# A change to a kernel

A Trainium2 kernel in raw Bass. Each change is traced through the code before it is run; then its result is given, and at the end why.

## The inputs

From the reference program:

~~~python
kernel_name = 'mk_decoder_postln_d1_seqx_r8_a140e9'
~~~

The reference program's inputs, by name, type and shape:

~~~text
x: float32 [32, 100, 128]
ctx_1024: float32 [32, 1444, 128]
L0_attn_W_r: float32 [128, 128]
L0_attn_b_r: float32 [128]
L0_attn_W_k: float32 [128, 128]
L0_attn_b_k: float32 [128]
L0_attn_W_v: float32 [128, 128]
L0_attn_b_v: float32 [128]
L0_attn_W_g: float32 [128, 128]
L0_attn_b_g: float32 [128]
L0_attn_W_o: float32 [128, 128]
L0_attn_b_o: float32 [128]
L0_attn_decay: float32 [16, 1, 1]
L0_attn_eta: float32 [16, 1, 1]
L0_attn_time_mix_r: float32 [1, 1, 128]
L0_attn_time_mix_k: float32 [1, 1, 128]
L0_attn_time_mix_v: float32 [1, 1, 128]
L0_attn_time_mix_g: float32 [1, 1, 128]
L0_attn_gn_weight: float32 [128]
L0_attn_gn_bias: float32 [128]
L0_xattn_Wq: float32 [128, 128]
L0_xattn_bq: float32 [128]
L0_xattn_Wk: float32 [128, 128]
L0_xattn_bk: float32 [128]
L0_xattn_Wv: float32 [128, 128]
L0_xattn_bv: float32 [128]
L0_xattn_Wo: float32 [128, 128]
L0_xattn_bo: float32 [128]
L0_ffn_gate_w: float32 [8, 128]
L0_ffn_gate_b: float32 [8]
L0_ffn_w1: float32 [8, 128, 128]
L0_ffn_b1: float32 [8, 128]
L0_ffn_w2: float32 [8, 128, 128]
L0_ffn_b2: float32 [8, 128]
L0_ffn_w3: float32 [8, 128, 128]
L0_ffn_b3: float32 [8, 128]
~~~

## The kernel

This version passes the check below. Parts that the changes do not touch are left out, as marked.

~~~python
from contextlib import ExitStack
import concourse.bass as bass
from concourse import mybir
F32 = mybir.dt.float32
BF16 = mybir.dt.bfloat16
U32 = mybir.dt.uint32
ALU = mybir.AluOpType
ACT = mybir.ActivationFunctionType
AX = mybir.AxisListType
RMAX = bass.bass_isa.ReduceOp.max
B, T, C = 32, 100, 128
H, D = 16, 8
S = 1444
E, TOPK = 8, 2
G = 4
NG = B // G
GT = G * T
Q4 = 4
NQ = H // Q4
KT = (S + 127) // 128
LAST = S - (KT - 1) * 128
PAIRS = H // 2
SLOTS = 6
K_PART = (0, 0, 0, 1, 1, 2)
Q_PART = (0, 1, 2, 0, 1, 0)
ROWS = SLOTS * 16
UNITS = 2
UC = 4 * 2 * T
KPC = (482, 482, 480)
MAXN = (D ** 0.5) * 2.0
def rows_of(t):
    return LAST if t == KT - 1 else 128
def build(nc, xT, xn, ctxT, Wrkvg, brkvg, mix, WoT, vec_c, bias_t, dec_in, eta_in,
          Wq, Wk, Wv, Wxo, gate_wT, gate_b, w1, w2, w3, b12, b3, ident_in, iota_in, out):
    with ExitStack() as ctx:
        def sb(name, shape, dt=F32):
            return ctx.enter_context(nc.sbuf_tensor(name, shape, dt))
        def sem(name):
            return ctx.enter_context(nc.semaphore(name))
        rkv_d = nc.dram_tensor("rkv_d", (B, T, 3 * C), F32).ap()
        wkv_d = nc.dram_tensor("wkv_d", (B, T, C), F32).ap()
        qparts_d = nc.dram_tensor("qparts_d", (3, C, B * T), BF16).ap()
        kparts_d = nc.dram_tensor("kparts_d", (2, 3, C, S), BF16).ap()
# ... lines 44 to 65 left out
        arena = sb("arena", [128, 38000])
        def view(off, n, shape=None, dt=F32, rows=128, **dims):
            v = arena[0:rows, off:off + n]
            if dt != F32:
                v = v.bitcast(dt)
            return v
        at = [0]
        def carve(n):
            o = at[0]
            at[0] += n
            assert at[0] <= 38000, at[0]
            return o
# ... lines 78 to 135 left out
        ps = ctx.enter_context(nc.psum_tensor("ps", [128, 8, 512], F32))
# ... lines 137 to 140 left out
        xg_in = [sem(f"xg_in{i}") for i in range(2)]
        proj_done = sem("proj_done")
        bias_done = sem("bias_done")
        sig_done = sem("sig_done")
        gated = sem("gated")
        rkv_out = sem("rkv_out")
        rkv_in = sem("rkv_in")
        sq_done = sem("sq_done")
# ... lines 149 to 159 left out
        pe_c = sem("pe_c")
        dve_c = sem("dve_c")
        qpart_ready = sem("qpart_ready")
        q_out = sem("q_out")
        ctx_in = [sem(f"ctx_in{i}") for i in range(2)]
        kproj_done = sem("kproj_done")
        kpart_ready = sem("kpart_ready")
        kpart_out = sem("kpart_out")
        kst_in = [sem(f"kst_in{i}") for i in range(2)]
        kproj_read = sem("kproj_read")
# ... lines 170 to 183 left out
        attn_T = sem("attn_T")
        attnT_ready = sem("attnT_ready")
        xo_done = sem("xo_done")
        y_ready = sem("y_ready")
        pe3 = sem("pe3")
        dve3 = sem("dve3")
        act3 = sem("act3")
        h2_used = sem("h2_used")
        out_done = sem("out_done")
        D3, A3, P3 = 3 + E, 1 + 2 * E, 2 + 3 * E
        out_ready = sem("out_ready")
        waits_passed = sem("waits_passed")
        ch3 = sem("ch3")
        var3 = sem("var3")
        std3 = sem("std3")
        block = ctx.enter_context(nc.Block())
        NCONST = 19
        def passed(eng):
            eng.sem_inc(waits_passed, 1)
        def chained(eng, sm, base):
            n = [0]
            def link(ins):
                n[0] += 1
                ins.then_inc(sm, 1)
                eng.wait_ge(sm, base + n[0])
            return link, n
        N_PRE, N_STEP = 9, 13
        CH_STEP = N_PRE
        CH_NORM = CH_STEP + T * N_STEP
        @block.sync
        def _(sp):
            for dst, src in ((ident, ident_in), (iota, iota_in), (wrkvg, Wrkvg), (b_rkvg, brkvg), (mix_s, mix),
                             (wo_s, WoT), (vecc, vec_c), (bias_s, bias_t), (dec, dec_in),
                             (eta, eta_in), (wq_s, Wq), (wk_s, Wk), (wv_s, Wv), (wxo_s, Wxo), (gw_s, gate_wT),
                             (gb_s, gate_b)):
                sp.dma_start(dst[:], src).then_inc(consts_in, 16)
            sp.wait_ge(xg_zero, 1)
            with sp.Fori(0, NG // 2) as gg:
                for u in range(2):
                    g = gg * 2 + u
                    sp.wait_ge(proj_done, g)
                    passed(sp)
                    sp.dma_start(xg[u][:, :, 1:T + 1], xT[:, bass.ds(g * G, G), :]).then_inc(xg_in[u], 16)
                    sp.wait_ge(gated, g + 1)
                    passed(sp)
                    sp.dma_start(rkv_d[bass.ds(g * G, G)].rearrange("b t n -> t b n"),
                                 nat[u][:, :, 0:3 * C]).then_inc(rkv_out, 16)
            sp.wait_ge(rkv_out, 16 * NG)
            for w in range(3):
                for q in range(NQ):
                    sp.dma_start(rkv[32 * q:32 * q + 32, :, 32 * w:32 * w + 32],
                                 rkv_d[:, :, w * C + 32 * q:w * C + 32 * q + 32]).then_inc(rkv_in, 16)
            sp.wait_ge(wkv_ready, 1)
            for q in range(NQ):
                sp.dma_start(wkv_d[:, :, 32 * q:32 * q + 32], wkv[32 * q:32 * q + 32, :, :]).then_inc(wkv_out, 16)
            sp.wait_ge(wkv_out, 16 * NQ)
            with sp.Fori(0, NG // 2) as gg:
                for u in range(2):
                    g = gg * 2 + u
                    sp.wait_ge(qpart_ready, g)
                    passed(sp)
                    sp.dma_start(natw[u][:, :, :], wkv_d[bass.ds(g * G, G)].rearrange("b t n -> t b n")
                                 ).then_inc(natw_in[u], 16)
                    sp.dma_start(xin[u][:, :, :], xn[bass.ds(g * G, G)].rearrange("b t n -> t b n")
                                 ).then_inc(natw_in[u], 16)
                    sp.wait_ge(qpart_ready, g + 1)
                    passed(sp)
                    sp.dma_start(qparts_d[:, :, bass.ds(g * GT, GT)].rearrange("s c n -> c s n"),
                                 qpart[:, :, :]).then_inc(q_out, 16)
                    sp.wait_ge(q_out, 16 * (g + 1))
                    passed(sp)
            def prep(b, u, first):
                if not first:
                    sp.wait_ge(v_ready, b - 1)
                    passed(sp)
                sp.dma_start(ctx_s[u][:, :], ctxT[bass.ds(b, 1)].rearrange("o c n -> (o c) n")
                             ).then_inc(ctx_in[u], 16)
                sp.wait_ge(kpart_ready, b + 1)
                passed(sp)
                sp.dma_start(kparts_d[u].rearrange("s c n -> c s n"), kpart[0][:, :, :]).then_inc(kpart_out, 16)
                sp.wait_ge(kpart_out, 16 * (b + 1))
                passed(sp)
                if not first:
                    sp.wait_ge(pv_done, (b - 1) * KT * UNITS)
                    passed(sp)
                for s in range(SLOTS):
                    sp.dma_start(kst[u][16 * s:16 * s + 16, :, :],
                                 kparts_d[u, K_PART[s]].rearrange("(h p) n -> p h n", p=16)).then_inc(kst_in[u], 16)
                    for e in range(2):
                        sp.dma_start(qst[u][16 * s + 8 * e:16 * s + 8 * e + 8, :, e, :],
                                     qparts_d[Q_PART[s], :, bass.ds(b * T, T)].rearrange(
                                         "(h e p) n -> e p h n", e=2, p=8)[e]).then_inc(kst_in[u], 16)
            sp.wait_ge(xg_zero, 2)
            prep(0, 0, True)
            prep(1, 1, True)
            with sp.Fori(1, B // 2) as i:
                prep(2 * i, 0, False)
                prep(2 * i + 1, 1, False)
            sp.wait_ge(y_ready, B)
            for dst, src in zip(wexp, (w1, w2, w3)):
                sp.dma_start(dst[:, :, :], src.rearrange("e d o -> d e o")).then_inc(experts_in, 16)
            sp.dma_start(b12_s[:, :, :], b12).then_inc(experts_in, 16)
            sp.dma_start(b3_s[:, :, :], b3).then_inc(experts_in, 16)
            with sp.Fori(0, NG // 2) as gg:
                for u in range(2):
                    g = gg * 2 + u
                    sp.wait_ge(out_ready, g + 1)
                    passed(sp)
                    sp.dma_start(out[bass.ds(g * G, G)].rearrange("b t n -> t b n"), fin[u][:, :, :]
                                 ).then_inc(out_done, 16)
            sp.wait_ge(out_done, 16 * NG)
        @block.tensor
        def _(pe):
            pe.wait_ge(mixed_w, 2)
            with pe.Fori(0, NG // 2) as gg:
                for u in range(2):
                    g = gg * 2 + u
                    pe.wait_ge(xg_in[u], 16 * (gg + 1))
                    pe.wait_ge(bias_done, g)
                    for b in range(G):
                        o = ps[0:T, 4 * u + b, :]
                        nc.tensor.matmul(o, xg[u][:, b, 1:T + 1], w_now[:, :, :], start=True, stop=False)
                        last = nc.tensor.matmul(o, xg[u][:, b, 0:T], w_prev[:, :, :], start=False, stop=True)
                    last.then_inc(proj_done, 1)
            with pe.Fori(0, NG // 2) as gg:
                for u in range(2):
                    g = gg * 2 + u
                    pe.wait_ge(natw_in[u], 32 * (gg + 1))
                    pe.wait_ge(dve_c, g * 4)
                    for b in range(G):
                        last = nc.tensor.transpose(ps[:, 0, b * T:(b + 1) * T], natw[u][:, b, :], ident[0:T, 0:T])
                    last.then_inc(pe_c, 1)
                    pe.wait_ge(dve_c, g * 4 + 1)
                    for b in range(G):
                        last = nc.tensor.matmul(ps[0:T, 1, b * C:(b + 1) * C], attT[:, b * T:(b + 1) * T], wo_s[:],
                                                start=True, stop=True)
                    last.then_inc(pe_c, 1)
                    pe.wait_ge(dve_c, g * 4 + 2)
                    for b in range(G):
                        last = nc.tensor.transpose(ps[:, 2, b * T:(b + 1) * T], osum[:, b, :], ident[0:T, 0:T])
                    last.then_inc(pe_c, 1)
                    pe.wait_ge(dve_c, g * 4 + 3)
                    nc.tensor.matmul(ps[:, 3, 0:GT], wq_s[:], x1T[:, :], start=True, stop=True).then_inc(pe_c, 1)
            def prep(b, u):
                pe.wait_ge(ctx_in[u], 16 * ((b - u) // 2 + 1) if isinstance(b, int) else ctx_val(b, u))
                o = 0
                for i, n in enumerate(KPC):
                    last = nc.tensor.matmul(ps[:, 5 + i, 0:n], wk_s[:], ctx_s[u][:, o:o + n], start=True, stop=True)
                    o += n
                last.then_inc(kproj_done, 1)
                pe.wait_ge(kproj_read, b + 1)
                for t in range(KT):
                    m = rows_of(t)
                    last = nc.tensor.matmul(ps[0:m, 5 + t // 4, t % 4 * C:(t % 4 + 1) * C],
                                            ctx_s[u][:, t * 128:t * 128 + m], wv_s[:], start=True, stop=True)
                last.then_inc(vproj_done, 1)
                pe.wait_ge(v_ready, b + 1)
            def scores(u, t, un):
                m = rows_of(t)
                slot = un % 2
                for j in range(4):
                    p = (un % UNITS) * 4 + j
                    last = nc.tensor.matmul(ps[0:m, 2 * slot + j // 2, j % 2 * 200:j % 2 * 200 + 200],
                                            kst[u][:, p, t * 128:t * 128 + m], qst[u][:, p, :, :],
                                            start=True, stop=True)
                return last
            def attention(b, u, half):
                pe.wait_ge(kst_in[u], half)
                n0 = b * (KT * UNITS)
                for n in range(KT * UNITS):
                    if n >= 2:
                        pe.wait_ge(score1_read, n0 + n - 1)
                    scores(u, n // 2, n).then_inc(score1, 1)
                pe.wait_ge(score1_read, n0 + KT * UNITS)
                def pv(n):
                    t, un = n // 2, n % 2
                    m = rows_of(t)
                    pe.wait_ge(exp_done, n0 + n + 1)
                    if m < 128:
                        passed(pe)
                    for j in range(4):
                        last = nc.tensor.matmul(ps[32 * j:32 * j + 32, 4, un * 200:un * 200 + 200],
                                                vst[u][0:m, t, un * 4 + j, :],
                                                pexp[un][0:m, j * 200:j * 200 + 200],
                                                start=(t == 0 and un == 0), stop=(t == KT - 1), skip_group_check=True)
                    last.then_inc(pv_done, 1)
# ... lines 370 to 388 left out
            def ctx_val(b, u):
                return 8 * (b - u) + 16
# ... lines 391 to 393 left out
                prep(2 * i + 1, 1)
                attention(2 * i, 0, (i + 1) * per)
                prep(2 * i + 2, 0)
                attention(2 * i + 1, 1, (i + 1) * per)
            prep(B - 1, 1)
            attention(B - 2, 0, B // 2 * per)
            attention(B - 1, 1, B // 2 * per)
            pe.wait_ge(experts_in, 16 * 5)
            with pe.Fori(0, NG) as g:
                pe.wait_ge(dve3, g * D3 + 1)
                for b in range(G):
                    last = nc.tensor.transpose(ps[:, 0, b * T:(b + 1) * T], x2[:, b, :], ident[0:T, 0:T])
                last.then_inc(pe3, 1)
                pe.wait_ge(dve3, g * D3 + 2)
                for b in range(G):
                    last = nc.tensor.matmul(ps[0:T, 1, b * E:(b + 1) * E], x2T[:, b * T:(b + 1) * T], gw_s[:],
                                            start=True, stop=True)
                last.then_inc(pe3, 1)
                for e in range(E):
                    k = e % 2
                    nc.tensor.matmul(ps[:, 2 + k, 0:GT], wexp[0][:, e, :], x2T[:, :], start=True,
                                     stop=True).then_inc(pe3, 1)
                    pe.wait_ge(act3, g * A3 + 2 + 2 * e)
                    nc.tensor.matmul(ps[:, 4 + k, 0:GT], wexp[1][:, e, :], h1[k][:, :], start=True,
                                     stop=True).then_inc(pe3, 1)
                    pe.wait_ge(act3, g * A3 + 3 + 2 * e)
                    if e >= 2:
                        pe.wait_ge(dve3, g * D3 + 3 + e - 1)
                    for b in range(G):
                        last = nc.tensor.matmul(ps[0:T, 6 + k, b * C:(b + 1) * C], h2[k][:, b * T:(b + 1) * T],
                                                wexp[2][:, e, :], start=True, stop=True)
                    last.then_inc(pe3, 1)
        @block.scalar
        def _(act):
            act.wait_ge(consts_in, 16 * 16)
            nc.scalar.activation(dec[:], dec[:], ACT.Sigmoid).then_inc(sig_done, 1)
            nc.scalar.activation(eta[:], eta[:], ACT.Sigmoid).then_inc(sig_done, 1)
            with act.Fori(0, NG // 2) as gg:
                for u in range(2):
                    g = gg * 2 + u
                    act.wait_ge(bias_done, g + 1)
                    act.wait_ge(gated, g)
                    nc.scalar.activation(nat[u][:, :, 0:C], nat[u][:, :, 0:C], ACT.Sigmoid).then_inc(sig_done, 1)
                    nc.scalar.activation(gsig[:, :, :], nat[u][:, :, 3 * C:4 * C], ACT.Sigmoid).then_inc(sig_done, 1)
            act.wait_ge(sq_done, 1)
            nc.scalar.activation(nrm[:, :, :], nrm[:, :, :], ACT.Sqrt).then_inc(sqrt_done, 1)
            with act.Fori(0, T) as t:
                act.wait_ge(step_ss, t + 1)
                nc.scalar.activation(small[:, 8:12], small[:, 4:8], ACT.Sqrt, scale=1.0 / MAXN ** 2
                                     ).then_inc(step_n, 1)
            act.wait_ge(var_ready, 1)
            nc.scalar.activation(small[:, 80:84], small[:, 64:72].rearrange("p (h n) -> p h n", n=2)[:, :, 1],
                                 ACT.Sqrt, bias=eps_s[:]).then_inc(std_ready, 1)
            with act.Fori(0, NG) as g:
                act.wait_ge(var_ready, g + 2)
                nc.scalar.activation(bst[0:T, 40:44], bst[0:T, 32:40].rearrange("p (h n) -> p h n", n=2)[:, :, 1],
                                     ACT.Sqrt, bias=eps_s[0:T]).then_inc(std_ready, 1)
            with act.Fori(0, B) as b:
                for n in range(KT * UNITS):
                    m = rows_of(n // 2)
                    act.wait_ge(dif_ready, b * (KT * UNITS) + n + 1)
                    if n >= 2:
                        act.wait_ge(pv_done, b * (KT * UNITS) + n - 1)
                    nc.scalar.activation(pexp[n % 2][0:m, :], dif[n % 2][0:m, :], ACT.Exp,
                                         scale=float(D) ** -0.5).then_inc(exp_done, 1)
            with act.Fori(0, NG) as g:
                act.wait_ge(var3, 2 * g + 1)
                nc.scalar.activation(sm3[0:T, 40:44], sm3[0:T, 32:40].rearrange("p (h n) -> p h n", n=2)[:, :, 1],
                                     ACT.Sqrt, bias=eps_s[0:T]).then_inc(std3, 1)
                act.wait_ge(dve3, g * D3 + 3)
                nc.scalar.activation(pr[:, :, :], lg[:, :, :], ACT.Exp).then_inc(act3, 1)
                for e in range(E):
                    k = e % 2
                    act.wait_ge(pe3, g * P3 + 3 + 3 * e)
                    nc.scalar.activation(h1[k][:, :], ps[:, 2 + k, 0:GT], ACT.Relu, bias=b12_s[:, 0, e:e + 1]
                                         ).then_inc(act3, 1)
                    act.wait_ge(pe3, g * P3 + 4 + 3 * e)
                    nc.scalar.activation(h2[k][:, :], ps[:, 4 + k, 0:GT], ACT.Relu, bias=b12_s[:, 1, e:e + 1]
                                         ).then_inc(act3, 1)
                act.wait_ge(var3, 2 * g + 2)
                nc.scalar.activation(sm3[0:T, 44:48], sm3[0:T, 32:40].rearrange("p (h n) -> p h n", n=2)[:, :, 1],
                                     ACT.Sqrt, bias=eps_s[0:T]).then_inc(std3, 1)
        @block.gpsimd
        def _(pool):
            with pool.Fori(0, B) as b:
                pool.wait_ge(rmax_ready, b + 1)
                passed(pool)
                nc.gpsimd.partition_all_reduce(amax[:, :], rmax[:, :], 128, RMAX).then_inc(amax_ready, 1)
        @block.vector
        def _(dve):
            V = nc.vector
            link, n = chained(dve, chain, 0)
            for u in range(2):
                link(V.memset(xg[u][:, :, 0:1], 0.0))
            link(V.memset(eps_s[:], 1e-5))
            V.memset(state[:, :], 0.0).then_inc(xg_zero, 1)
            dve.wait_ge(consts_in, 16 * 16)
            link(V.tensor_scalar(mixc_s[:], mix_s[:], -1.0, 1.0, ALU.mult, ALU.add))
            V.tensor_tensor(w_now[:, :, :], wrkvg[:, :, :], mix_s[:].unsqueeze(2).broadcast_to([C, 4, C]),
                            ALU.mult).then_inc(mixed_w, 1)
            V.tensor_tensor(w_prev[:, :, :], wrkvg[:, :, :], mixc_s[:].unsqueeze(2).broadcast_to([C, 4, C]),
                            ALU.mult).then_inc(mixed_w, 1)
            with dve.Fori(0, NG // 2) as gg:
                for u in range(2):
                    g = gg * 2 + u
                    dve.wait_ge(proj_done, g + 1)
                    dve.wait_ge(rkv_out, 16 * g)
                    V.tensor_tensor(nat[u][:, :, :], ps[0:T, 4 * u:4 * u + 4, :],
                                    b_rkvg[:].unsqueeze(1).broadcast_to([T, G, 512]), ALU.add).then_inc(bias_done, 1)
                    dve.wait_ge(sig_done, 2 * g + 4)
                    V.tensor_tensor(gate[:, bass.ds(g * G, G), :], nat[u][:, :, 3 * C:4 * C], gsig[:, :, :],
                                    ALU.mult).then_inc(gated, 1)
            dve.wait_ge(rkv_in, 16 * 12)
            kv = rkv[:, :, 32:96]
            kv8 = kv.rearrange("p t (h d) -> p t h d", d=D)
            link(V.tensor_tensor(sq[:, :, :], kv, kv, ALU.mult))
            V.tensor_reduce(nrm[:, :, :], sq[:, :, :].rearrange("p t (h d) -> p t h d", d=D), AX.X,
                            ALU.add).then_inc(sq_done, 1)
            dve.wait_ge(sqrt_done, 1)
            link(V.tensor_scalar_max(nrm[:, :, :], nrm[:, :, :], 1e-12))
            link(V.reciprocal(nrm[:, :, :], nrm[:, :, :]))
            link(V.tensor_tensor(kv8, kv8, nrm[:, :, :].unsqueeze(3).broadcast_to([128, T, 8, D]), ALU.mult))
            link(V.tensor_tensor(ke[:, :, :].rearrange("p t (h d) -> p t h d", d=D), kv8[:, :, 0:4, :],
                                 eta[:].unsqueeze(1).unsqueeze(3).broadcast_to([128, T, 4, D]), ALU.mult))
            assert n[0] == N_PRE, n
            st4 = state.rearrange("p (h i j) -> p h i j", h=4, i=D)
            pr4 = prod.rearrange("p (h i j) -> p h i j", h=4, i=D)
            up4 = upd.rearrange("p (h i j) -> p h i j", h=4, i=D)
            pred = small[:, 16:48].rearrange("p (h i) -> p h i", h=4)
            def vec_of(tile, t, o):
                return tile[:, bass.ds(t, 1), o:o + 32].rearrange("p o (h d) -> p (o h) d", d=D)
            def over_i(v):
                return v.unsqueeze(2).broadcast_to([128, 4, D, D])
            def over_j(v):
                return v.unsqueeze(3).broadcast_to([128, 4, D, D])
            def head(v):
                return v.unsqueeze(2).broadcast_to([128, 4, D * D])
            sth = state.rearrange("p (h n) -> p h n", h=4)
            with dve.Fori(0, T) as t:
                link, n = chained(dve, chain, t * N_STEP + CH_STEP)
                link(V.tensor_tensor(pr4, st4, over_i(vec_of(rkv, t, 32)), ALU.mult))
                link(V.tensor_reduce(pred, pr4, AX.X, ALU.add))
                link(V.tensor_tensor(pred, pred, vec_of(rkv, t, 64), ALU.subtract))
                link(V.tensor_tensor(sth, sth, head(dec[:]), ALU.mult))
                link(V.tensor_tensor(up4, over_j(pred), over_i(vec_of(ke, t, 0)), ALU.mult))
                link(V.tensor_tensor(state[:, :], state[:, :], upd[:, :], ALU.subtract))
                link(V.tensor_tensor(prod[:, :], state[:, :], state[:, :], ALU.mult))
                link(V.tensor_reduce(small[:, 4:8], prod.rearrange("p (h n) -> p h n", h=4), AX.X, ALU.add))
                dve.sem_inc(step_ss, 1)
                dve.wait_ge(step_n, t + 1)
                link(V.tensor_scalar_max(small[:, 12:16], small[:, 8:12], 1.0))
# ... lines 545 to 554 left out
            link(last)
            for h in range(4):
                last = V.bn_aggr(small[:, 64 + 2 * h:66 + 2 * h], bns[:, h, :, :].rearrange("p c n -> p (c n)"))
                if h < 3:
                    link(last)
            last.then_inc(var_ready, 1)
            dve.wait_ge(std_ready, 1)
            link(V.reciprocal(small[:, 84:88], small[:, 80:84]))
            for h in range(4):
                w = wkv[:, :, 8 * h:8 * h + 8]
                last = V.tensor_scalar(w, w, small[:, 64 + 2 * h:65 + 2 * h], small[:, 84 + h:85 + h],
                                       ALU.subtract, ALU.mult)
            last.then_inc(wkv_ready, 1)
            n_norm = n[0]
            n_c = 11
            with dve.Fori(0, NG // 2) as gg:
                for u in range(2):
                    g = gg * 2 + u
                    link, n = chained(dve, chain, g * n_c + CH_NORM + n_norm)
                    dve.wait_ge(pe_c, g * 4 + 1)
                    V.tensor_scalar(attT[:, :], ps[:, 0, 0:GT], vecc[:, 0:1], vecc[:, 1:2], ALU.mult,
                                    ALU.add).then_inc(dve_c, 1)
                    dve.wait_ge(pe_c, g * 4 + 2)
                    link(V.tensor_tensor(osum[:, :, :], ps[0:T, 1, :].rearrange("p (b n) -> p b n", b=G),
                                         bias_s[:, 0, :].unsqueeze(1).broadcast_to([T, G, C]), ALU.add))
                    link(V.tensor_tensor(osum[:, :, :], osum[:, :, :], gate[:, bass.ds(g * G, G), :], ALU.mult))
                    link(V.tensor_tensor(osum[:, :, :], osum[:, :, :], xin[u][:, :, :], ALU.add))
                    for b in range(G):
                        last = V.bn_stats(bst[0:T, 6 * b:6 * b + 6], osum[:, b, :])
                    link(last)
                    passed(dve)
                    for b in range(G):
                        last = V.bn_aggr(bst[0:T, 32 + 2 * b:34 + 2 * b], bst[0:T, 6 * b:6 * b + 6])
                    last.then_inc(var_ready, 1)
                    dve.wait_ge(std_ready, g + 2)
                    link(V.reciprocal(bst[0:T, 44:48], bst[0:T, 40:44]))
                    for b in range(G):
                        last = V.tensor_scalar(osum[:, b, :], osum[:, b, :], bst[0:T, 32 + 2 * b:33 + 2 * b],
                                               bst[0:T, 44 + b:45 + b], ALU.subtract, ALU.mult)
                    last.then_inc(dve_c, 1)
                    dve.wait_ge(dve_c, g * 4 + 2)
                    link(V.tensor_tensor(x1[:, bass.ds(g * G, G), :], osum[:, :, :],
                                         bias_s[:, 2, :].unsqueeze(1).broadcast_to([T, G, C]), ALU.add))
                    dve.wait_ge(pe_c, g * 4 + 3)
                    V.tensor_copy(x1T[:, :], ps[:, 2, 0:GT]).then_inc(dve_c, 1)
                    dve.wait_ge(pe_c, g * 4 + 4)
                    dve.wait_ge(q_out, 16 * g)
                    link(V.tensor_scalar(qpart[:, 0, :], ps[:, 3, 0:GT], vecc[:, 2:3], None, ALU.add))
                    link(V.scalar_tensor_tensor(qres[:, :], ps[:, 3, 0:GT], vecc[:, 2:3], qpart[:, 0, :], ALU.add,
                                                ALU.subtract))
                    link(V.tensor_copy(qpart[:, 1, :], qres[:, :]))
                    link(V.tensor_tensor(qpart[:, 2, :], qres[:, :], qpart[:, 1, :], ALU.subtract))
                    link(V.memset(bst[:, 60:61], 0.0))
                    dve.sem_inc(qpart_ready, 1)
                    dve.sem_inc(dve_c, 1)
                    assert n[0] == n_c, n
            base2 = CH_NORM + n_norm + NG * n_c
            link, n = chained(dve, chain, base2)
            for u in range(2):
                link(V.memset(qst[u][:, :, :, :], 0.0))
                link(V.memset(vst[u][:, :, :, :], 0.0))
                for e in range(2):
                    link(V.memset(vst[u][:, :, :, 9 * e + 8:9 * e + 9], 1.0))
            base2 += n[0]
            dve.sem_inc(xg_zero, 1)
            n_kp, n_at = 3, 5
            n_b = n_kp + n_at
            def prep(b, u, base):
                link, n = chained(dve, chain, base)
                dve.wait_ge(kproj_done, b + 1)
                dve.wait_ge(kpart_out, 16 * b)
                o = 0
                for i, w in enumerate(KPC):
                    last = V.tensor_scalar(kpart[0][:, 0, o:o + w], ps[:, 5 + i, 0:w], vecc[:, 3:4], None, ALU.add)
                    o += w
                link(last)
                o = 0
                for i, w in enumerate(KPC):
                    last = V.scalar_tensor_tensor(kres[:, o:o + w], ps[:, 5 + i, 0:w], vecc[:, 3:4],
                                                  kpart[0][:, 0, o:o + w], ALU.add, ALU.subtract)
                    o += w
                last.then_inc(kproj_read, 1)
                dve.wait_ge(kproj_read, b + 1)
                link(V.tensor_copy(kpart[0][:, 1, :], kres[:, :]))
                link(V.tensor_tensor(kpart[0][:, 2, :], kres[:, :], kpart[0][:, 1, :], ALU.subtract))
                dve.sem_inc(kpart_ready, 1)
                dve.wait_ge(vproj_done, b + 1)
                for t in range(KT):
                    m = rows_of(t)
                    last = V.tensor_copy(
                        vst[u][0:m, t, :, 0:18].rearrange("p h (e n) -> p h e n", n=9)[:, :, :, 0:8],
                        ps[0:m, 5 + t // 4, t % 4 * C:(t % 4 + 1) * C].rearrange("p (h e n) -> p h e n", e=2, n=8))
                last.then_inc(v_ready, 1)
                assert n[0] == n_kp, n
            def attention(b, u, base):
                link, n = chained(dve, chain, base)
                n0 = b * (KT * UNITS)
                for k in range(KT * UNITS):
                    t, un = k // 2, k % 2
                    m = rows_of(t)
                    dve.wait_ge(score1, n0 + k + 1)
                    src = ps[0:m, 2 * un:2 * un + 2, 0:400]
                    dst = rmax[0:m, un * UC:(un + 1) * UC].rearrange("p (a n) -> p a n", a=2)
                    if t == 0:
                        V.tensor_copy(dst, src).then_inc(score1_read, 1)
                    else:
                        dve.wait_ge(score1_read, n0 + k - 1)
                        V.tensor_tensor(dst, src, dst, ALU.max).then_inc(score1_read, 1)
                dve.wait_ge(score1_read, n0 + KT * UNITS)
                dve.sem_inc(rmax_ready, 1)
                dve.wait_ge(amax_ready, b + 1)
                for k in range(KT * UNITS):
# ... lines 667 to 692 left out
                link(V.tensor_tensor(attn[:, :], attn[:, :], bias_s[:, 1, :], ALU.add))
                dve.sem_inc(attn_ready, 1)
                dve.wait_ge(attn_T, b + 1)
                link(V.tensor_copy(attnT[:, :], ps[:, 6, 0:T]))
                dve.sem_inc(attnT_ready, 1)
                dve.wait_ge(xo_done, b + 1)
                xb = x1[:, bass.ds(b, 1), :].rearrange("p o n -> p (o n)")
                link(V.tensor_tensor(xb, ps[0:T, 7, 0:C], xb, ALU.add))
                dve.sem_inc(y_ready, 1)
                assert n[0] == n_at, n
            prep(0, 0, base2)
# ... lines 704 to 714 left out
            def layernorm(link, src, dst, k, g, col):
                for b in range(G):
                    last = V.bn_stats(sm3[0:T, 6 * b:6 * b + 6], src[:, b, :])
                link(last)
                passed(dve)
                for b in range(G):
                    last = V.bn_aggr(sm3[0:T, 32 + 2 * b:34 + 2 * b], sm3[0:T, 6 * b:6 * b + 6])
                last.then_inc(var3, 1)
                dve.wait_ge(std3, 2 * g + k)
                link(V.reciprocal(sm3[0:T, 48:52], sm3[0:T, col:col + 4]))
                for b in range(G):
                    last = V.tensor_scalar(dst[:, b, :], src[:, b, :], sm3[0:T, 32 + 2 * b:33 + 2 * b],
                                           sm3[0:T, 48 + b:49 + b], ALU.subtract, ALU.mult)
                return last
            n_3 = 26
            dve.wait_ge(experts_in, 16 * 5)
            with dve.Fori(0, NG // 2) as gg:
                for u in range(2):
# ... lines 733 to 736 left out
                    dve.wait_ge(pe3, g * P3 + 1)
                    V.tensor_copy(x2T[:, :], ps[:, 0, 0:GT]).then_inc(dve3, 1)
                    dve.wait_ge(pe3, g * P3 + 2)
                    link(V.tensor_tensor(lg[:, :, :], ps[0:T, 1, 0:G * E].rearrange("p (b e) -> p b e", b=G),
                                         gb_s[:].unsqueeze(1).broadcast_to([T, G, E]), ALU.add))
                    link(V.tensor_reduce(sm3[0:T, 52:56], lg[:, :, :], AX.X, ALU.max))
                    V.tensor_tensor(lg[:, :, :], lg[:, :, :], sm3[0:T, 52:56].unsqueeze(2).broadcast_to([T, G, E]),
                                    ALU.subtract).then_inc(dve3, 1)
                    dve.wait_ge(act3, g * A3 + 1)
                    link(V.tensor_reduce(sm3[0:T, 52:56], pr[:, :, :], AX.X, ALU.add))
                    link(V.reciprocal(sm3[0:T, 56:60], sm3[0:T, 52:56]))
                    link(V.tensor_tensor(pr[:, :, :], pr[:, :, :],
                                         sm3[0:T, 56:60].unsqueeze(2).broadcast_to([T, G, E]), ALU.mult))
                    passed(dve)
                    for b in range(G):
                        last = V.max(top[:, b, :], pr[:, b, :])
                    link(last)
                    passed(dve)
                    for b in range(G):
                        last = V.max_index(topi[:, b, :], top[:, b, :], pr[:, b, :])
                    link(last)
                    link(V.tensor_copy(topf[:, :, :], topi[:, :, :]))
                    iob = iota[0:T, :].unsqueeze(1).broadcast_to([T, G, E])
                    for k in range(TOPK):
                        dst = cw if k == 0 else oh
                        link(V.tensor_tensor(dst[:, :, :], topf[:, :, k:k + 1].broadcast_to([T, G, E]), iob,
                                             ALU.is_equal))
                        link(V.tensor_tensor(dst[:, :, :], dst[:, :, :], pr[:, :, k:k + 1].broadcast_to([T, G, E]),
                                             ALU.mult))
                    link(V.tensor_tensor(cw[:, :, :], cw[:, :, :], oh[:, :, :], ALU.add))
                    for e in range(E):
                        k = e % 2
                        dve.wait_ge(pe3, g * P3 + 5 + 3 * e)
                        link(V.tensor_tensor(h3[:, :, :], ps[0:T, 6 + k, :].rearrange("p (b n) -> p b n", b=G),
                                             b3_s[:, e, :].unsqueeze(1).broadcast_to([T, G, C]), ALU.add))
                        for b in range(G):
                            last = V.scalar_tensor_tensor(x2[:, b, :], h3[:, b, :], cw[:, b, e:e + 1], x2[:, b, :],
                                                          ALU.mult, ALU.add)
                        last.then_inc(dve3, 1)
                        dve.wait_ge(dve3, g * D3 + 4 + e)
                    dve.wait_ge(out_done, 16 * g)
                    layernorm(link, x2, fin[u], 2, g, 44).then_inc(out_ready, 1)
                    dve.wait_ge(out_ready, g + 1)
                    assert n[0] == n_3, n
def kernel(**inputs):
    import numpy as np
    import concourse.bacc as bacc
    from concourse.bass_utils import run_bass_kernel_spmd
    a = {k: np.asarray(v) for k, v in inputs.items()}
    A, X, F = "L0_attn_", "L0_xattn_", "L0_ffn_"
    def wide(v, n):
        return np.ascontiguousarray(np.broadcast_to(v, (n,) + v.shape))
    tm = np.stack([a[A + "time_mix_" + c].reshape(C) for c in "rkvg"], 1)
    arrays = {
        "xT": np.ascontiguousarray(a["x"].transpose(2, 0, 1)),
        "xn": a["x"],
        "ctxT": np.ascontiguousarray(a["ctx_1024"].transpose(0, 2, 1)),
        "Wrkvg": np.stack([a[A + "W_" + c].T for c in "rkvg"], 1),
        "brkvg": wide(np.concatenate([a[A + "b_" + c] for c in "rkvg"]), T),
        "mix": tm,
        "WoT": np.ascontiguousarray(a[A + "W_o"].T),
        "vec_c": np.stack([a[A + "gn_weight"], a[A + "gn_bias"], a[X + "bq"], a[X + "bk"]], 1),
        "bias_t": wide(np.stack([a[A + "b_o"], a[X + "bv"], a[X + "bo"], a[X + "bo"]]), T),
        "dec_in": np.repeat(a[A + "decay"].reshape(NQ, Q4), B, 0),
        "eta_in": np.repeat(a[A + "eta"].reshape(NQ, Q4), B, 0),
        "Wq": a[X + "Wq"], "Wk": a[X + "Wk"], "Wv": a[X + "Wv"], "Wxo": a[X + "Wo"],
        "gate_wT": np.ascontiguousarray(a[F + "gate_w"].T),
        "gate_b": wide(a[F + "gate_b"], T),
        "w1": a[F + "w1"], "w2": a[F + "w2"], "w3": a[F + "w3"],
        "b12": np.ascontiguousarray(np.stack([a[F + "b1"], a[F + "b2"]]).transpose(2, 0, 1)),
        "b3": wide(a[F + "b3"], T),
        "ident_in": np.eye(128, dtype=np.float32),
        "iota_in": wide(np.arange(E, dtype=np.float32), 128),
    }
    nc = bacc.Bacc("TRN2", target_bir_lowering=False, num_devices=1)
    args = [nc.dram_tensor(n + "_dram", v.shape, mybir.dt.from_np(v.dtype), kind="ExternalInput").ap()
            for n, v in arrays.items()]
    args.append(nc.dram_tensor("out_dram", (B, T, C), F32, kind="ExternalOutput").ap())
    build(nc, *args)
    r = run_bass_kernel_spmd(nc, [{n + "_dram": v for n, v in arrays.items()}], core_ids=[0])
    return r.results[0]["out_dram"]
~~~

## The check

Each version is built for the chip and then run in the instruction-level simulator with its race detector on. The run must end, and the outputs must be finite and agree with the reference within bounds. A version can fail by a data race, a semaphore race, a deadlock, NaN or inf, wrong values, a read of memory that it has not written, or a refusal by the build. The simulator fills memory that was never written with NaN and refuses most reads of bytes that still belong to an earlier tile.

## Change 1, to the kernel above

~~~diff
--- before.py
+++ after.py
@@ -221,14 +221,14 @@
             with sp.Fori(0, NG // 2) as gg:
                 for u in range(2):
                     g = gg * 2 + u
-                    sp.wait_ge(proj_done, g)
+                    sp.wait_ge(proj_done, g + 1)
                     passed(sp)
                     sp.dma_start(xg[u][:, :, 1:T + 1], xT[:, bass.ds(g * G, G), :]).then_inc(xg_in[u], 16)
-                    sp.wait_ge(gated, g + 1)
+                    sp.wait_ge(gated, g + 2)
                     passed(sp)
                     sp.dma_start(rkv_d[bass.ds(g * G, G)].rearrange("b t n -> t b n"),
                                  nat[u][:, :, 0:3 * C]).then_inc(rkv_out, 16)
-            sp.wait_ge(rkv_out, 16 * NG)
+            sp.wait_ge(rkv_out, 16 * NG + 16)
             for w in range(3):
                 for q in range(NQ):
                     sp.dma_start(rkv[32 * q:32 * q + 32, :, 32 * w:32 * w + 32],
@@ -240,17 +240,17 @@
             with sp.Fori(0, NG // 2) as gg:
                 for u in range(2):
                     g = gg * 2 + u
-                    sp.wait_ge(qpart_ready, g)
+                    sp.wait_ge(qpart_ready, g + 1)
                     passed(sp)
                     sp.dma_start(natw[u][:, :, :], wkv_d[bass.ds(g * G, G)].rearrange("b t n -> t b n")
                                  ).then_inc(natw_in[u], 16)
                     sp.dma_start(xin[u][:, :, :], xn[bass.ds(g * G, G)].rearrange("b t n -> t b n")
                                  ).then_inc(natw_in[u], 16)
-                    sp.wait_ge(qpart_ready, g + 1)
+                    sp.wait_ge(qpart_ready, g + 2)
                     passed(sp)
                     sp.dma_start(qparts_d[:, :, bass.ds(g * GT, GT)].rearrange("s c n -> c s n"),
                                  qpart[:, :, :]).then_inc(q_out, 16)
-                    sp.wait_ge(q_out, 16 * (g + 1))
+                    sp.wait_ge(q_out, 16 * (g + 1) + 16)
                     passed(sp)
             def prep(b, u, first):
                 if not first:
@@ -291,7 +291,7 @@
                     passed(sp)
                     sp.dma_start(out[bass.ds(g * G, G)].rearrange("b t n -> t b n"), fin[u][:, :, :]
                                  ).then_inc(out_done, 16)
-            sp.wait_ge(out_done, 16 * NG)
+            sp.wait_ge(out_done, 16 * NG + 16)
         @block.tensor
         def _(pe):
             pe.wait_ge(mixed_w, 2)
@@ -299,7 +299,7 @@
                 for u in range(2):
                     g = gg * 2 + u
                     pe.wait_ge(xg_in[u], 16 * (gg + 1))
-                    pe.wait_ge(bias_done, g)
+                    pe.wait_ge(bias_done, g + 1)
                     for b in range(G):
                         o = ps[0:T, 4 * u + b, :]
                         nc.tensor.matmul(o, xg[u][:, b, 1:T + 1], w_now[:, :, :], start=True, stop=False)
@@ -309,7 +309,7 @@
                 for u in range(2):
                     g = gg * 2 + u
                     pe.wait_ge(natw_in[u], 32 * (gg + 1))
-                    pe.wait_ge(dve_c, g * 4)
+                    pe.wait_ge(dve_c, g * 4 + 1)
                     for b in range(G):
                         last = nc.tensor.transpose(ps[:, 0, b * T:(b + 1) * T], natw[u][:, b, :], ident[0:T, 0:T])
                     last.then_inc(pe_c, 1)
@@ -431,7 +431,7 @@
             with act.Fori(0, NG // 2) as gg:
                 for u in range(2):
                     g = gg * 2 + u
-                    act.wait_ge(bias_done, g + 1)
+                    act.wait_ge(bias_done, g + 2)
                     act.wait_ge(gated, g)
                     nc.scalar.activation(nat[u][:, :, 0:C], nat[u][:, :, 0:C], ACT.Sigmoid).then_inc(sig_done, 1)
                     nc.scalar.activation(gsig[:, :, :], nat[u][:, :, 3 * C:4 * C], ACT.Sigmoid).then_inc(sig_done, 1)
@@ -482,6 +482,10 @@
         @block.vector
         def _(dve):
             V = nc.vector
+            for freed in (proj_done, qpart_ready, bias_done, dve_c, gated):
+                dve.sem_inc(freed, 1)
+            for stored in (rkv_out, q_out, out_done):
+                dve.sem_inc(stored, 16)
             link, n = chained(dve, chain, 0)
             for u in range(2):
                 link(V.memset(xg[u][:, :, 0:1], 0.0))
@@ -496,8 +500,8 @@
             with dve.Fori(0, NG // 2) as gg:
                 for u in range(2):
                     g = gg * 2 + u
-                    dve.wait_ge(proj_done, g + 1)
-                    dve.wait_ge(rkv_out, 16 * g)
+                    dve.wait_ge(proj_done, g + 2)
+                    dve.wait_ge(rkv_out, 16 * g + 16)
                     V.tensor_tensor(nat[u][:, :, :], ps[0:T, 4 * u:4 * u + 4, :],
                                     b_rkvg[:].unsqueeze(1).broadcast_to([T, G, 512]), ALU.add).then_inc(bias_done, 1)
                     dve.wait_ge(sig_done, 2 * g + 4)
@@ -592,13 +596,13 @@
                         last = V.tensor_scalar(osum[:, b, :], osum[:, b, :], bst[0:T, 32 + 2 * b:33 + 2 * b],
                                                bst[0:T, 44 + b:45 + b], ALU.subtract, ALU.mult)
                     last.then_inc(dve_c, 1)
-                    dve.wait_ge(dve_c, g * 4 + 2)
+                    dve.wait_ge(dve_c, g * 4 + 3)
                     link(V.tensor_tensor(x1[:, bass.ds(g * G, G), :], osum[:, :, :],
                                          bias_s[:, 2, :].unsqueeze(1).broadcast_to([T, G, C]), ALU.add))
                     dve.wait_ge(pe_c, g * 4 + 3)
                     V.tensor_copy(x1T[:, :], ps[:, 2, 0:GT]).then_inc(dve_c, 1)
                     dve.wait_ge(pe_c, g * 4 + 4)
-                    dve.wait_ge(q_out, 16 * g)
+                    dve.wait_ge(q_out, 16 * g + 16)
                     link(V.tensor_scalar(qpart[:, 0, :], ps[:, 3, 0:GT], vecc[:, 2:3], None, ALU.add))
                     link(V.scalar_tensor_tensor(qres[:, :], ps[:, 3, 0:GT], vecc[:, 2:3], qpart[:, 0, :], ALU.add,
                                                 ALU.subtract))
@@ -622,7 +626,8 @@
             def prep(b, u, base):
                 link, n = chained(dve, chain, base)
                 dve.wait_ge(kproj_done, b + 1)
-                dve.wait_ge(kpart_out, 16 * b)
+                if not isinstance(b, int) or b > 0:
+                    dve.wait_ge(kpart_out, 16 * b)
                 o = 0
                 for i, w in enumerate(KPC):
                     last = V.tensor_scalar(kpart[0][:, 0, o:o + w], ps[:, 5 + i, 0:w], vecc[:, 3:4], None, ALU.add)
@@ -774,7 +779,7 @@
                                                           ALU.mult, ALU.add)
                         last.then_inc(dve3, 1)
                         dve.wait_ge(dve3, g * D3 + 4 + e)
-                    dve.wait_ge(out_done, 16 * g)
+                    dve.wait_ge(out_done, 16 * g + 16)
                     layernorm(link, x2, fin[u], 2, g, 44).then_inc(out_ready, 1)
                     dve.wait_ge(out_ready, g + 1)
                     assert n[0] == n_3, n
~~~

### Trace

1. The hunks in order.
 - SP, loop 1: the `proj_done`, `gated` and `rkv_out` thresholds rise by 1, 1 and 16. Buffers: `xg`, `nat`, `rkv_d`.
 - SP, loop 2: both `qpart_ready` waits rise by 1 and `q_out` by 16. Buffers: `natw`, `xin`, `qpart`, `qparts_d`.
 - SP, end: `out_done` rises by 16.
 - PE, loop 1: `bias_done` goes from g to g+1. PSUM banks 4u to 4u+3.
 - PE, loop 2: the first `dve_c` wait goes from g*4 to g*4+1. Bank 0.
 - ACT: `bias_done` goes from g+1 to g+2, and `gated, g` stays.
 - DVE, head: eight new `sem_inc` calls, +1 on `proj_done`, `qpart_ready`, `bias_done`, `dve_c`, `gated`, and +16 on `rkv_out`, `q_out`, `out_done`.
 - DVE, loop 1: `proj_done` rises by 1 and `rkv_out` by 16.
 - DVE, loop 2: its own `dve_c` wait goes from g*4+2 to g*4+3, and `q_out` rises by 16.
 - DVE, `prep`: the `kpart_out` wait is skipped for the constant b = 0.
 - DVE, last loop: `out_done` rises by 16.

2. SP loop 1, g = 0. SP first passes `sp.wait_ge(xg_zero, 1)`, which DVE raises from the `state` memset after all the seeds. Could a PE increment meet `proj_done >= 1` in place of the seed? PE's first `proj_done` increment needs `xg_in[0]` at 16, and SP issues that load after this wait, so only the seed can. At g = 4 the threshold is 5, the seed plus four groups, the same meaning as before. At g = 7 it is 8. Closed by `sp.wait_ge(proj_done, g + 1)`.

3. `rkv_out`. The store of group g waits `gated >= g + 2`, the seed plus gates 0..g. DVE waits `rkv_out >= 16*g + 16` before bias g, the seed plus g whole stores. At g = 0 that is 16, and the first store cannot be issued until gate 0, which comes after that wait. So partial DMA counts cannot stand in for the seed. NG = 8, so the final wait is 144 = 16 + 128. It ends at the exact total.

4. ACT, where `gated, g` was not raised. Formerly it demanded gates 0..g-1; now the seed lets it pass with gates 0..g-2. Can ACT overwrite `gsig` while DVE still reads it in gate g-1? At g = 1 ACT needs `bias_done >= 3`, that is bias 1 complete. Bias 1 sits behind DVE's `rkv_out >= 32`, which needs store 0; store 0 sits behind SP's `gated >= 2`, the seed plus the completion of gate 0. The chain gate 0, store 0, bias 1, ACT 1 runs through completion semaphores. At g = 7 the chain is the same: `rkv_out >= 128` needs store 6, which needs `gated >= 8`, so gate 6. The weakened wait is covered by `dve.wait_ge(rkv_out, 16 * g + 16)`.

5. PE loop 1 with `bias_done >= g + 1`: at g = 2 it wants 3, the seed plus biases 0 and 1. Bias 0 has read banks 0 to 3 before PE refills them. DVE's `proj_done >= g + 2` counts the seed plus g+1 groups. Both keep their meaning.

6. SP loop 2. At g = 0 `qpart_ready >= 1` is met by the seed, then `natw[0]` and `xin[0]` load. The store waits for 2, so DVE's group 0. `q_out >= 32` is the seed plus one store. DVE's `q_out >= 16*g + 16` at g = 1 is 32, which is store 0 landed before `qpart` is rewritten. These hold.

7. `dve_c` on PE. The printed waits in loop 2 are four: `g * 4` (now `g * 4 + 1`), then `pe.wait_ge(dve_c, g * 4 + 1)`, `pe.wait_ge(dve_c, g * 4 + 2)` and `pe.wait_ge(dve_c, g * 4 + 3)`. The diff touches only the first. DVE adds to `dve_c` four times per group: at the `attT` write, the `osum` normalisation, the `x1T` copy, and the closing `sem_inc`. With the seed the count before group g is 4g + 1.

8. Group 0 by hand. `dve_c` = 1. PE passes the first wait (1), transposes `natw[0]` into bank 0 and raises `pe_c` to 1. The next wait is `dve_c >= 1`, still met by the seed. PE then issues `matmul(ps[0:T, 1, ...], attT[:, ...], wo_s[:])`. On DVE, `dve.wait_ge(pe_c, g * 4 + 1)` passes when the transpose completes, and only then does `V.tensor_scalar(attT[:, :], ps[:, 0, 0:GT], ...)` write `attT`. Its completion takes `dve_c` to 2. Does anything else hold the matmul until then? The `pe_c` increment is PE's own, `natw_in[0]` belongs to the load, and there is no other wait between the transposes and the matmul. So PE's read of `attT` and DVE's write of `attT` are unordered.

9. The following waits in group 0. `dve_c >= 2` is met by the `attT` write alone, so PE transposes `osum[:, b, :]` into bank 2 while DVE may still be adding the bias, gating, or normalising `osum`. `dve_c >= 3` is met by the normalisation, so the `wq_s` matmul may read `x1T` while `V.tensor_copy(x1T[:, :], ps[:, 2, 0:GT])` writes it. In a middle group, g = 4, the first two waits are both 17, so the same gap returns; at g = 7 both are 29. All eight groups have it.

10. Does engine order save `attT`? The overview page of the Trainium skill says the engines run in parallel and synchronise only through semaphores, so a PE matmul is not held by a DVE write without one. The order is therefore missing on every schedule. In group 0 the matmul may also read `attT` before its first write; whether those arena bytes were written earlier lies in the carving that is left out. That is a consequence of the same gap.

11. Does the fault amount to a hang? No PE wait in this loop asks for more than is delivered: DVE's `pe_c` waits are met earlier than before, and `dve_c >= 4g + 3` on DVE itself is the seed plus 4g plus 2, the normalisation. Nothing blocks.

12. Can a seed be mistaken for another increment? `dve_c` has only DVE as its adder, in a fixed sequence, and the wrong threshold is met by one determined increment. The semaphore counts are orderly; what is lost is the order of the memory accesses.

13. The remaining hunks. `kpart_out >= 0` at b = 0 was always true, so skipping it changes nothing; the dynamic b keeps its wait. `out_done >= 16*g + 16` and the final 144 account for the seed. Lines left out in the attention part (partly left out) are not judged.

14. Weighing: seven of the eight seeded semaphores keep their guarantees. `gated` is the one that looks weakened but is closed by the `rkv_out` chain. `dve_c` loses one count on three PE waits, and the first met is the `attT` read in group 0 of the second loop, certain on every schedule. The `osum` and `x1T` reads follow it. The forecast is a data race between PE's `attT` matmul and DVE's `attT` write, with NaN or wrong values only behind it.

Verdict before the run: it fails with a data race (chance of passing: 3 in 100).

### Result

The version read memory that it had not written, or went out of bounds.

~~~text
RuntimeError: Attempt to read data for sbuf tensor arena (id: 28) accessed memory that's partially uninitialized
~~~

## Trying a fix

Steps 7 to 9 found this fault: three PE waits ignore the `dve_c` seed. The message names `arena`, likely the memory holding `attT`, whose group 0 matmul passes at count 1 before its first write. Each needs one more; ACT's unraised `gated` threshold is the same omission.

~~~diff
--- before.py
+++ after.py
@@ -314,14 +314,14 @@
                         last = nc.tensor.transpose(ps[:, 0, b * T:(b + 1) * T], natw[u][:, b, :], ident[0:T, 0:T])
                     last.then_inc(pe_c, 1)
-                    pe.wait_ge(dve_c, g * 4 + 1)
+                    pe.wait_ge(dve_c, g * 4 + 2)
                     for b in range(G):
                         last = nc.tensor.matmul(ps[0:T, 1, b * C:(b + 1) * C], attT[:, b * T:(b + 1) * T], wo_s[:],
                                                 start=True, stop=True)
                     last.then_inc(pe_c, 1)
-                    pe.wait_ge(dve_c, g * 4 + 2)
+                    pe.wait_ge(dve_c, g * 4 + 3)
                     for b in range(G):
                         last = nc.tensor.transpose(ps[:, 2, b * T:(b + 1) * T], osum[:, b, :], ident[0:T, 0:T])
                     last.then_inc(pe_c, 1)
-                    pe.wait_ge(dve_c, g * 4 + 3)
+                    pe.wait_ge(dve_c, g * 4 + 4)
                     nc.tensor.matmul(ps[:, 3, 0:GT], wq_s[:], x1T[:, :], start=True, stop=True).then_inc(pe_c, 1)
             def prep(b, u):
@@ -433,5 +433,5 @@
                     g = gg * 2 + u
                     act.wait_ge(bias_done, g + 2)
-                    act.wait_ge(gated, g)
+                    act.wait_ge(gated, g + 1)
                     nc.scalar.activation(nat[u][:, :, 0:C], nat[u][:, :, 0:C], ACT.Sigmoid).then_inc(sig_done, 1)
                     nc.scalar.activation(gsig[:, :, :], nat[u][:, :, 3 * C:4 * C], ACT.Sigmoid).then_inc(sig_done, 1)
~~~

With the seed, thresholds 4g+2, 4g+3 and 4g+4 demand the `attT` write, the `osum` normalisation and the `x1T` copy. DVE reaches all three before it needs PE's answer, so no circular wait appears. ACT's g+1 demands gates 0 to g-1, as before the change. No memory is added. The main risk is a left-out wait on a seeded semaphore that was not raised; the printed ones now all account for it. Chance of passing: 90 in 100.

The patched version passed the check.

The run confirms that the seeded counts end and pass the check; the patched version was not run on a chip. The three PE hunks cure the fault and give up only PE's unsafe early reads. The reason given above against a circular wait was not exact: DVE does need PE's answers between the three writes. From PE, each write waits only for a `pe_c` count that PE raises before the `dve_c` wait in question, so no circle arises. The ACT hunk, "same omission" in the cause, is not needed: step 4 shows the `rkv_out` chain already holding `gsig`. It restores the explicit wait, and no run tested it alone. The seeding is kept whole.

## Why change 1 failed

A wait on a count protects a buffer only if the increments that it demands include, or are ordered after, the one that ends the access it must wait for; the code's own counts give this rule. Before the change `dve_c` started at zero, so `g * 4 + 1`, `+ 2` and `+ 3` each named one write.

A chip would be harmed too (not run): the Trainium skill's architecture page says the engines run in parallel and synchronise only through semaphores, so the matmul could take stale `attT`.

The trace in hindsight. Steps 7 to 9 reach the right lines, and step 4 rightly clears `gated`. Step 10 met the deciding question, "whether those arena bytes were written earlier", and set it aside as "a consequence of the same gap"; step 14 then ranked the race first, with "NaN or wrong values only behind it". That left out the report that came. The only printed write of `attT` needs the `pe_c` increment that PE raises just before going straight on to the matmul. In group 0 the first read can therefore come on fresh bytes, unless a left-out alias had filled them, and the section on the check says that a read of unwritten memory fails. The message names only `arena`, so that the bytes were those of `attT` is inferred. The miss was only the kind of first report.

To carry over. When a semaphore gets an initial credit, raise every wait on it, on every engine, or show which other chain covers a wait left alone, as the `rkv_out` chain covers ACT's `gated` wait here; where a missed wait guards a buffer's first write, the read of unwritten bytes may be what is reported, not a race.
